# A change to a kernel

A Trainium2 kernel in Tile for eight cores. Each change is traced through the code before it is run; then its result is given, and at the end why.

## The inputs

From the reference program:

~~~python
kernel_name = 'mk_prb_d2_jaxref_r8_f4cc2d'
~~~

The reference program's inputs, by name, type and shape, before any split over the cores:

~~~text
L0_attn_hidden_states: bfloat16 [1, 1024, 512]
L0_attn_q_a_w: bfloat16 [512, 192]
L0_attn_q_a_norm_w: bfloat16 [192]
L0_attn_q_b_w: bfloat16 [192, 6144]
L0_attn_kv_a_w: bfloat16 [512, 128]
L0_attn_kv_a_norm_w: bfloat16 [64]
L0_attn_kv_b_w: bfloat16 [64, 8192]
L0_attn_o_w: bfloat16 [4096, 512]
L0_attn_idx_wq_w: bfloat16 [512, 2048]
L0_attn_idx_wk_w: bfloat16 [512, 128]
L0_attn_idx_weights_w: bfloat16 [512, 16]
L0_ffn_w1: bfloat16 [1376, 512]
L0_ffn_w3: bfloat16 [1376, 512]
L0_ffn_w2: bfloat16 [512, 1376]
L0_ffn_lora_A1: bfloat16 [16, 512]
L0_ffn_lora_B1: bfloat16 [1376, 16]
L0_ffn_lora_A3: bfloat16 [16, 512]
L0_ffn_lora_B3: bfloat16 [1376, 16]
L0_ffn_lora_A2: bfloat16 [16, 1376]
L0_ffn_lora_B2: bfloat16 [512, 16]
L1_attn_Wq: bfloat16 [512, 512]
L1_attn_Wkv: bfloat16 [512, 256]
L1_attn_Wo: bfloat16 [512, 512]
L1_attn_bo: bfloat16 [512]
L1_ffn_inter_w: bfloat16 [512, 2048]
L1_ffn_inter_b: bfloat16 [2048]
L1_ffn_output_w: bfloat16 [2048, 512]
L1_ffn_output_b: bfloat16 [512]
~~~

## The kernel

This version passes the check below. Parts that the changes do not touch are left out, as marked.

~~~python
from statistics import NormalDist
import ml_dtypes
import numpy as np
import concourse.bass as bass
from concourse import mybir
BF = mybir.dt.bfloat16
F32 = mybir.dt.float32
H16 = mybir.dt.float16
A = mybir.AluOpType
AF = mybir.ActivationFunctionType
AX = mybir.AxisListType
ALL = ("core_a", "core_b", "hbm")
RG = [list(range(8))]
NI = 5
WIN = 20.0
Q0 = [0, 16, 32, 48, 64, 64, 96, 96]
CH = [(0,), (1,), (2,), (3,), (4, 5), (6, 7)]
def input_shard_spec():
    return {
        "L0_attn_q_b_w": (None, ALL),
        "L0_attn_kv_b_w": (None, ALL),
        "L0_attn_o_w": (ALL, None),
        "L0_ffn_w1": (ALL, None),
        "L0_ffn_w3": (ALL, None),
        "L0_ffn_w2": (ALL, None),
        "L0_ffn_lora_B1": (ALL, None),
        "L0_ffn_lora_B3": (ALL, None),
        "L0_ffn_lora_B2": (ALL, None),
    }
def _tables():
    p = np.arange(128)
    bft = np.zeros((8, 128, 1024 + 16 + 128), np.float32)
    f32t = np.zeros((8, 128, 160), np.float32)
    nd = NormalDist()
    inv = 1.0 / 10000.0 ** (np.arange(0, 64, 2, dtype=np.float32) / 64)
    for c in range(8):
        pos = 128 * (p // 16) + 16 * c + p % 16
        k = np.arange(1024)
        bft[c, :, 0:1024] = np.where(k[None, :] <= pos[:, None], 0.0, -1e30)
        bft[c, :, 1024:1040] = (p[:, None] <= 16 * c + np.arange(16)[None, :]).astype(np.float32)
        ang = pos[:, None].astype(np.float32) * inv[None, :].astype(np.float32)
        cs, sn = np.cos(ang), np.sin(ang)
        tab = np.concatenate([cs, cs, -sn, sn], 1)
        bft[c, :, 1040:1168] = tab
        f32t[c, :, 0:128] = tab
        for i in range(128):
            n = float(max(pos[i] + 1, 129))
            z = nd.inv_cdf(1.0 - min(127.5 / n, 0.97))
            f32t[c, i, 128] = 1.0 / (128.0 * (i // 16 + 1))
            f32t[c, i, 129] = z
            f32t[c, i, 130] = 1.0 / (n * nd.pdf(z))
        f32t[c, :, 131:131 + NI + 1] = WIN * 2.0 ** -np.arange(0, NI + 1)
        f32t[c, :, 140:148] = np.arange(8)
    n8 = np.arange(128)
    mg = np.zeros((128, 16, 32), np.float32)
    for g in range(16):
        for q in range(32):
            mg[:, g, q] = (q == 8 * (g % 4) + n8 % 8)
    cb = np.concatenate([np.eye(128, dtype=np.float32), mg.reshape(128, 512)], 1)
    b16 = ml_dtypes.bfloat16
    return bft.astype(b16), f32t, cb.astype(b16)
def kernel(tc, ins, outs):
    nc = tc.nc
    PE, V, S, G, SY = nc.tensor, nc.vector, nc.scalar, nc.gpsimd, nc.sync
    out = outs[0]
    bft_np, f32t_np, cb_np = _tables()
    d_bft = nc.inline_tensor(bft_np, name="tab_bf")
    d_f32 = nc.inline_tensor(f32t_np, name="tab_f32")
    d_cb = nc.inline_tensor(cb_np, name="tab_c")
    def I(n):
        return ins[n][tuple(slice(None) for _ in ins[n].shape)]
    with tc.sbuf_pool(name="sb", bufs=1) as sb, tc.psum_pool(name="pS", bufs=2) as pS, tc.psum_pool(name="pA", bufs=4) as pA, tc.manual_schedule():
        TAGS = {"wiq": "big", "evo": "big", "wf2": "big", "ew13": "big2", "wf1": "big2", "eq0": "e8a", "wo1": "e8a", "eq1": "e8b", "wqP": "e8b",
                "QT": "e8c", "Wg": "wg", "mvo": "wg", "eO": "e8c", "qpe": "f4a", "eB": "f4a", "q1": "f4b", "KV1": "f4b", "q2": "f4c", "V1": "f4c", "iqT": "P2", "hT": "wp",
                "w13": "f4e", "OT": "f4e", "mw13": "f3a", "gl": "f3a", "lA2": "f3b", "gT": "f3b", "jf": "f4g", "QT1": "f4g", "ixs": "f4h", "O1T": "f4h", "O1": "w2", "mB": "ikrow", "O0": "f4g",
                "sl1": "w2", "mw2": "kb", "bi": "wo0", "bo2": "kb", "wkv1": "lA", "bft": "f5", "wq1": "f5", "ixb": "f2a", "x1": "f2a", "jb": "f2b", "mask": "f2b",
                "xn": "f1a", "x2": "f1a", "mq0": "f1b", "xn1": "f1b", "mq1": "f1c", "x1T": "f1c", "x1h": "mk", "maskT": "mk", "gx": "e8c"}
        def t(shape, dt, name, tag=None, bufs=None):
            kw = {}
            tag = tag or TAGS.get(name)
            if tag:
                kw["tag"] = tag
            if bufs:
                kw["bufs"] = bufs
            return sb.tile(shape, dt, name=name, **kw)
        def psA(name="psa"):
            return pA.tile([128, 512], F32, name=name, tag="a")
        def psS(name="pss"):
            return pS.tile([128, 2, 512], F32, name=name, tag="s")
        def cpy(e, o, i):
            if e is S:
                S.activation(o, i, AF.Copy)
            else:
                e.tensor_copy(o, i)
        pid = SY.partition_id()
        xo = t([128, 512], BF, "xo")
        xsrc = I("L0_attn_hidden_states")[0].rearrange("(m c t) d -> c m t d", m=8, c=8)
        SY.dma_start(out=xo[:], in_=xsrc[bass.ds(pid, 1)])
        cb = t([128, 640], BF, "cb")
        S.dma_start(out=cb[:], in_=d_cb[:, :])
        ident = cb[:, 0:128]
        wp = t([128, 4, 448], BF, "wp")
        wiw = t([128, 4, 16], BF, "wiw")
# ... lines 104 to 107 left out
        S.dma_start(out=wp[:, :, 128:256], in_=I("L0_attn_idx_wk_w").rearrange("(k p) n -> p k n", p=128))
        SY.dma_start(out=wp[:, :, 0:128], in_=I("L0_attn_kv_a_w").rearrange("(k p) n -> p k n", p=128))
        S.dma_start(out=wiw[:], in_=I("L0_attn_idx_weights_w").rearrange("(k p) n -> p k n", p=128))
        SY.dma_start(out=wp[:, :, 256:448], in_=I("L0_attn_q_a_w").rearrange("(k p) n -> p k n", p=128))
        f32t = t([128, 160], F32, "f32t")
        SY.dma_start(out=f32t[:], in_=d_f32[:, :, :][bass.ds(pid, 1)])
        wiq = t([128, 4, 2048], BF, "wiq")
        wiqs = I("L0_attn_idx_wq_w").rearrange("(k p) n -> p k n", p=128)
        for b in range(4):
            SY.dma_start(out=wiq[:, :, 512 * b:512 * b + 512], in_=wiqs[:, :, 512 * b:512 * b + 512])
        w13 = t([86, 2, 2, 512], BF, "w13")
        lA = t([16, 2, 512], BF, "lA")
        lB = t([86, 2, 2, 16], BF, "lB")
        for i, n in enumerate(["L0_ffn_w1", "L0_ffn_w3"]):
            SY.dma_start(out=w13[:, i], in_=I(n).rearrange("(a p) d -> p a d", p=86))
        lA2 = t([16, 1376], BF, "lA2")
        lB2 = t([64, 16], BF, "lB2")
        w2 = t([64, 1376], BF, "w2")
        SY.dma_start(out=w2[:], in_=I("L0_ffn_w2"))
        qb0 = t([128, 768], BF, "qb0")
        qb1 = t([64, 768], BF, "qb1")
# ... lines 129 to 132 left out
        G.dma_start(out=qb0[:], in_=I("L0_attn_q_b_w")[0:128, :])
        G.dma_start(out=qb1[:], in_=I("L0_attn_q_b_w")[128:192, :])
        G.dma_start(out=kb[:], in_=I("L0_attn_kv_b_w"))
        G.dma_start(out=nq0[:], in_=I("L0_attn_q_a_norm_w")[0:128].unsqueeze(1))
        G.dma_start(out=nq1[:], in_=I("L0_attn_q_a_norm_w")[128:192].unsqueeze(1))
        G.dma_start(out=nkv[:], in_=I("L0_attn_kv_a_norm_w").unsqueeze(1))
# ... lines 139 to 141 left out
        G.dma_start(out=lA2[:], in_=I("L0_ffn_lora_A2"))
        G.dma_start(out=lB2[:], in_=I("L0_ffn_lora_B2"))
        bft = t([128, 1168], BF, "bft")
        SY.dma_start(out=bft[:], in_=d_bft[:, :, :][bass.ds(pid, 1)])
        cbias = bft[:, 0:1024]
        wo0 = t([128, 4, 512], BF, "wo0")
        SY.dma_start(out=wo0[:], in_=I("L0_attn_o_w").rearrange("(h p) n -> p h n", p=128))
        ones = t([128, 128], BF, "ones")
        G.memset(ones[:], 1.0)
        cap = t([128, 1], F32, "cap")
        G.memset(cap[:], 3e38)
        G.memset(cap[0:16, :], -1e29)
        zero16 = t([128, 272], BF, "zero16")
        G.memset(zero16[:], 0.0)
# ... lines 156 to 158 left out
        G.tensor_copy(wie[:].rearrange("p k n e -> p (k n) e"), wiw[:].rearrange("p k n -> p (k n)").unsqueeze(2).broadcast_to([128, 64, 8]))
        def allgather(dst, src, stream):
            with tc.collective(replica_groups=RG, shared_outs=[dst], sems=1, stream=stream) as cc:
                (rs,) = cc.sems
                inc = cc.remote_dma_broadcast_einops(dst, src, remote_sem=rs, repeat="R p f -> S p R f")
                cc.wait_inc(rs, inc, acquire=[dst])
        def ln_stats(x, tag):
            st = t([128, 6], F32, "st" + tag)
            mv = t([128, 2], F32, "mv" + tag)
            r = t([128, 2], F32, "r" + tag)
            V.bn_stats(st[:], x)
            V.bn_aggr(mv[:], st[:])
            S.activation(r[:, 0:1], mv[:, 1:2], AF.Sqrt, bias=eps[:])
            V.reciprocal(r[:, 1:2], r[:, 0:1])
            return mv[:, 0:1], r[:, 1:2]
        def rms(x, n, tag):
            j = t([128, n], BF, "rj" + tag)
            r = t([128, 3], F32, "rr" + tag)
            S.activation(j[:], x, AF.Square, accum_out=r[:, 0:1])
            S.activation(r[:, 1:2], r[:, 0:1], AF.Sqrt, scale=1.0 / n, bias=eps[:])
            V.reciprocal(r[:, 2:3], r[:, 1:2])
            return r[:, 2:3]
        def transpose4(src, dst, e=V):
            ps = psA()
            for k in range(4):
                PE.matmul(ps[:, 128 * k:128 * k + 128], lhsT=src[:, 128 * k:128 * k + 128], rhs=ident, start=True, stop=True)
            cpy(e, dst[:].rearrange("p k q -> p (k q)"), ps[:])
# ... lines 186 to 190 left out
        def heat(n):
            pw = psS("pw")
            for i in range(n):
                PE.matmul(pw[:, 0, 0:272], lhsT=zero16[:, 0:128], rhs=zero16[:], start=True, stop=True)
        def heatA(n):
            pw = psA("pw")
            for i in range(n):
                PE.matmul(pw[:, 0:272], lhsT=zero16[:, 0:128], rhs=zero16[:], start=True, stop=True)
# ... lines 199 to 234 left out
        def iq_head(hq):
            ps = psA()
            for hh in range(4):
                h = 4 * hq + hh
                for k in range(4):
                    for i, xx in enumerate((xnT, xlT)):
                        PE.matmul(ps[:, 128 * hh:128 * hh + 128], lhsT=wiq[:, k, 128 * h:128 * h + 128], rhs=xx[:, k, :], start=k + i == 0, stop=k + i == 4)
            return ps
        def iq_evac(hq, ps):
            pv = ps[:].rearrange("p (h g e) -> p g h e", h=4, e=8)
            hs = slice(4 * hq, 4 * hq + 4)
            S.activation(iqT[:, 0, :, hs, :], pv, AF.Copy)
            V.tensor_tensor(iqT[:, 1, :, hs, :], pv, iqT[:, 0, :, hs, :], A.subtract)
        p0 = iq_head(0)
        ps = psA()
# ... lines 250 to 257 left out
        ps = psA()
# ... lines 259 to 266 left out
        ps = psA()
# ... lines 268 to 283 left out
        ps = psA()
# ... lines 285 to 288 left out
        for src, dst in ((qb0, mq0), (qb1, mq1)):
# ... lines 290 to 303 left out
        ps = psA()
# ... lines 305 to 312 left out
        KTL = t([128, 8, 128], H16, "KTL")
        KTP = t([128, 8, 128], H16, "KTP")
# ... lines 315 to 323 left out
        RB = [t([128, 4, 1024], F32, "RB%d" % i, tag="P%d" % i) for i in range(2)]
        slot = [0]
        def score(g, eng):
# ... lines 327 to 336 left out
            R = RB[(slot[0] // 4) % 2][:, slot[0] % 4, 0:n]
# ... lines 338 to 344 left out
        def wsum(batch):
            for b in range(2):
                for g, R in batch:
                    gb = g // 4
                    nn = min(512, 128 * (g // 2 + 1) - 512 * b)
                    if nn <= 0:
                        continue
                    PE.matmul(ix[b][32 * gb:32 * gb + 32, 0:nn], lhsT=Wg[:, g, :], rhs=R[:, 512 * b:512 * b + nn], start=False, stop=False, tile_position=(0, 32 * gb), skip_group_check=True)
# ... lines 353 to 355 left out
        def lora_t():
            ps = psA()
            for i in range(2):
                for a in range(2):
                    PE.matmul(ps[0:16, 172 * i + 86 * a:172 * i + 86 * a + 86], lhsT=lB[:, i, a, :], rhs=ident[0:86, 0:86], start=True, stop=True)
            PE.matmul(ps[0:16, 344:408], lhsT=lB2[:], rhs=ident[0:64, 0:64], start=True, stop=True)
            S.activation(lBT[:].rearrange("p a b -> p (a b)"), ps[0:16, 0:344], AF.Copy, scale=2.0)
            S.activation(lB2T[:], ps[0:16, 344:408], AF.Copy, scale=2.0)
        def w13_piece(i, kp):
            ps = psA()
            for kk in range(2):
                k = 2 * kp + kk
                o = 172 * kk
                ks = slice(128 * k, 128 * k + 128)
                PE.matmul(ps[:, o:o + 172], lhsT=lA[:, i, ks], rhs=lBT[:, i, :], start=True, stop=False, skip_group_check=True)
                for a in range(2):
                    PE.matmul(ps[:, o + 86 * a:o + 86 * a + 86], lhsT=w13[:, i, a, ks], rhs=ident[0:86, 0:86], start=False, stop=True, skip_group_check=True)
            cpy(V if kp else S, mw13[:, i, 2 * kp:2 * kp + 2, :].rearrange("p k o -> p (k o)"), ps[:, 0:344])
        mw2 = t([128, 11, 64], H16, "mw2")
        S.activation(mw2[:, 10, :], ident[:, 0:64], AF.Copy, scale=0.0)
        def w2_piece(c):
            a0, a1 = ((0, 8), (8, 11))[c]
            ps = psA()
            for a in range(a0, a1):
                n = min(128, 1376 - 128 * a)
                o = ps[0:n, 64 * (a - a0):64 * (a - a0) + 64]
                PE.matmul(o, lhsT=lA2[:, 128 * a:128 * a + n], rhs=lB2T[:], start=True, stop=False, skip_group_check=True)
                PE.matmul(o, lhsT=w2[:, 128 * a:128 * a + n], rhs=ident[0:64, 0:64], start=False, stop=True, skip_group_check=True)
            if c == 0:
                S.activation(mw2[:, 0:8, :].rearrange("p a b -> p (a b)"), ps[:], AF.Copy)
            else:
                S.activation(mw2[:, 8:10, :].rearrange("p a b -> p (a b)"), ps[:, 0:128], AF.Copy)
                S.activation(mw2[0:96, 10, :], ps[0:96, 128:192], AF.Copy)
        ew13 = t([128, 8, 2, 4, 172], H16, "ew13")
        ew2 = t([128, 8, 11, 64], H16, "ew2")
        def w13_ag():
            allgather(ew13[:].rearrange("p r a b c -> p r (a b c)"), mw13[:].rearrange("p a b c -> p (a b c)"), "W13")
            allgather(ew2[:].rearrange("p r a b -> p r (a b)"), mw2[:].rearrange("p a b -> p (a b)"), "W2")
        C2b = bft[:, 1040:1104]
        S2b = bft[:, 1104:1168]
# ... lines 396 to 398 left out
        def qpe_mm():
            for c in range(4):
                ps = psA()
                o3 = ps[:].rearrange("p (r b) -> p r b", r=2)
                PE.matmul(o3, lhsT=qlT0[:], rhs=eq0[:, 2 * c:2 * c + 2, 1, :], start=True, stop=False)
                PE.matmul(o3, lhsT=qlT1[:], rhs=eq1[:, 2 * c:2 * c + 2, 1, :], start=False, stop=True)
                S.activation(qpe[:, 8 * c:8 * c + 8, :].rearrange("p h d -> p (h d)"), ps[:], AF.Copy)
        def rope():
            for c in range(2):
                hs = slice(16 * c, 16 * c + 16)
                V.tensor_tensor(q1[:, hs], qpe[:, hs], C2b.unsqueeze(1).broadcast_to([128, 16, 64]), A.mult)
                V.tensor_tensor(q2[:, hs, 0:32], qpe[:, hs, 32:64], S2b[:, 0:32].unsqueeze(1).broadcast_to([128, 16, 32]), A.mult)
                V.tensor_tensor(q2[:, hs, 32:64], qpe[:, hs, 0:32], S2b[:, 32:64].unsqueeze(1).broadcast_to([128, 16, 32]), A.mult)
                V.tensor_tensor(q1[:, hs], q1[:, hs], q2[:, hs], A.add)
        QT = t([128, 2, 16, 128], H16, "QT")
        def qt(hg, e=S):
            psl = psA("psl")
            psp = psA("psp")
            for p_ in range(4):
                c, o = 2 * hg + p_ // 2, 128 * (p_ % 2)
                sl = slice(128 * p_, 128 * p_ + 128)
                PE.matmul(psl[:, sl], lhsT=eq0[:, c, 0, o:o + 128], rhs=qlT0[:], start=True, stop=False)
                PE.matmul(psl[:, sl], lhsT=eq1[:, c, 0, o:o + 128], rhs=qlT1[:], start=False, stop=True)
                h = 8 * hg + 2 * p_
                PE.matmul(psp[:, sl], lhsT=q1[:, h:h + 2, :].rearrange("p h d -> p (h d)"), rhs=ident, start=True, stop=True)
            for i_, p_ in enumerate((psl, psp)):
                cpy(e, QT[:, i_, 4 * hg:4 * hg + 4, :].rearrange("p h q -> p (h q)"), p_[:])
        Vt = t([128, 8, 65], H16, "Vt")
        batches = [[15, 11, 7, 3], [14, 10, 6, 2], [13, 9, 5, 1], [12, 8, 4, 0]]
        pieces = {(0, 0): lora_t, (0, 2): lambda: w13_piece(0, 0), (0, 3): lambda: w13_piece(0, 1), (1, 2): lambda: w13_piece(1, 0),
                  (1, 3): lambda: w13_piece(1, 1), (2, 2): lambda: w2_piece(0), (2, 3): lambda: w2_piece(1)}
        prev = None
        for bi_, gs_ in enumerate(batches):
            cur = []
            for gi, g in enumerate(gs_):
                cur.append((g, score(g, (V, S, V, S)[gi] if bi_ % 2 else (S, V, S, V)[gi])))
                if gi == 1 and prev:
                    wsum(prev)
# ... lines 437 to 443 left out
                w13_ag()
        ps = psA()
        for j in range(8):
            PE.matmul(ps[:, 64 * j:64 * j + 64], lhsT=KTL[0:64, j, :], rhs=ident[0:64, 0:64], start=True, stop=True)
        S.activation(Vt[:, :, 0:64], ps[:].rearrange("p (j c) -> p j c", j=8), AF.Copy)
        G.memset(Vt[:, :, 64:65], 1.0)
        wsum(prev)
        x = t([128, 1024], F32, "ixs")
        xb = t([128, 1024], BF, "ixb")
        jb = t([128, 1024], BF, "jb")
        jf = t([128, 1024], F32, "jf")
        sm = t([128, 32], F32, "sm")
        for b in range(2):
            hb = slice(512 * b, 512 * b + 512)
            S.activation(jf[:, hb], ix[b][:], AF.Copy, accum_out=sm[:, b:b + 1])
            V.tensor_tensor(xb[:, hb], ix[b][:], cbias[:, hb], A.add)
        for b in range(2):
            hb = slice(512 * b, 512 * b + 512)
            S.activation(jf[:, hb], ix[b][:], AF.Square, accum_out=sm[:, 2 + b:3 + b])
            V.tensor_tensor(x[:, hb], ix[b][:], cbias[:, hb], A.add)
        def topk():
            V.tensor_tensor(sm[:, 4:6], sm[:, 0:4:2], sm[:, 1:4:2], A.add)
            V.tensor_scalar(sm[:, 4:6], sm[:, 4:6], f32t[:, 128:129], None, A.mult)
            V.scalar_tensor_tensor(sm[:, 6:7], sm[:, 4:5], sm[:, 4:5], sm[:, 5:6], A.mult, A.subtract)
            S.activation(sm[:, 7:8], sm[:, 6:7], AF.Sqrt, scale=-1.0, bias=eps[:])
            tt = t([128, 1], F32, "tt")
            V.scalar_tensor_tensor(tt[:], sm[:, 7:8], f32t[:, 129:130], sm[:, 4:5], A.mult, A.add)
            D = t([128, NI + 1], F32, "Dt")
            V.tensor_scalar(jb[:], xb[:], tt[:], 0.0, A.is_ge, A.add, accum_out=sm[:, 8:9])
            V.tensor_tensor(sm[:, 9:10], sm[:, 7:8], f32t[:, 130:131], A.mult)
            V.tensor_scalar(D[:], f32t[:, 131:131 + NI + 1], sm[:, 9:10], None, A.mult)
            V.tensor_scalar(sm[:, 8:9], sm[:, 8:9], -127.5, sm[:, 9:10], A.add, A.mult)
            V.tensor_tensor(tt[:], tt[:], sm[:, 8:9], A.add)
            for i in range(NI):
                V.tensor_scalar(jb[:], xb[:], tt[:], 0.0, A.is_ge, A.add, accum_out=sm[:, 5:6])
                V.tensor_scalar(sm[:, 6:7], sm[:, 5:6], 127.5, 0.5, A.is_ge, A.subtract)
                V.scalar_tensor_tensor(tt[:], D[:, i:i + 1], sm[:, 6:7], tt[:], A.mult, A.add)
            V.scalar_tensor_tensor(sm[:, 7:8], D[:, NI:NI + 1], 1.05, tt[:], A.mult, A.add)
            V.tensor_scalar(jb[:], xb[:], sm[:, 7:8], 0.0, A.is_ge, A.add, accum_out=sm[:, 8:9])
            V.scalar_tensor_tensor(jf[:], jb[:], -2e30, x[:], A.mult, A.add)
            V.max(sm[:, 16:24], jf[:])
            V.tensor_scalar(sm[:, 9:10], sm[:, 8:9], -1.0, 127.0, A.mult, A.add)
            V.scalar_tensor_tensor(sm[:, 24:32], f32t[:, 140:148], sm[:, 9:10], sm[:, 16:24], A.is_equal, A.mult, accum_out=sm[:, 10:11])
            V.tensor_scalar(sm[:, 11:12], sm[:, 10:11], cap[:], -1e29, A.min, A.max)
            mask = t([128, 1024], BF, "mask")
            V.tensor_scalar(mask[:], x[:], sm[:, 11:12], None, A.is_ge)
            return mask
        PT3 = [t([128, 2, 8, 4, 128], BF, "PT%d" % i, tag="P%d" % i) for i in range(3)]
        for i in (2, 0, 1):
            for j in range(1, 8):
                G.memset(PT3[i][:, :, j, :, 0:16 * j], 0.0)
        PH = [PT3[2], PT3[0], PT3[1], PT3[2]]
        qt(0)
        mask = topk()
        heat(14)
        def spack(ps, js):
            if len(js) == 1:
                w = 128 - Q0[js[0]]
                return [[ps[:, u, 0:4 * w].rearrange("p (h q) -> p h q", h=4) for u in range(2)]]
            w = 128 - Q0[js[0]]
            return [[ps[:, u, 4 * ji * w:4 * (ji + 1) * w].rearrange("p (h q) -> p h q", h=4) for u in range(2)] for ji in range(2)]
        def expall(P, ci, ps, scale):
            js = CH[ci]
            w = 128 - Q0[js[0]]
            if len(js) == 1:
                S.activation(P[:, :, js[0], :, Q0[js[0]]:128], ps[:, :, 0:4 * w].rearrange("p u (h q) -> p u h q", h=4), AF.Exp, scale=scale)
            else:
                S.activation(P[:, :, js[0]:js[0] + 2, :, Q0[js[0]]:128].rearrange("p u j h q -> p u (j h) q"),
                             ps[:, :, 0:8 * w].rearrange("p u (x q) -> p u x q", q=w), AF.Exp, scale=scale)
        def s0(hg, ci):
            ps = psS()
            pk = spack(ps, CH[ci])
            for ji, j in enumerate(CH[ci]):
                for i_, kk in enumerate((KTL, KTP)):
                    for u in range(2):
                        us = slice(64 * u, 64 * u + 64)
                        PE.matmul(pk[ji][u], lhsT=kk[us, j, :], rhs=QT[us, i_, 4 * hg:4 * hg + 4, Q0[j]:128], start=i_ == 0, stop=i_ == 1, tile_position=(64 * u, 0))
            expall(PH[hg], ci, ps, 192.0 ** -0.5)
        gl = t([128, 1376], H16, "gl")
        sl1 = t([128, 2, 344], F32, "sl1", tag="w2")
        def ffn0(c):
            p1 = psA("p1")
            p3 = psA("p3")
            for i, p_ in enumerate((p1, p3)):
                for k in range(4):
                    PE.matmul(p_[:, 0:344].rearrange("p (r o) -> p r o", r=2), lhsT=xnT[:, k, :], rhs=ew13[:, 2 * c:2 * c + 2, i, k, :], start=k == 0, stop=k == 3)
            cs = slice(344 * c, 344 * c + 344)
            S.activation(sl1[:, c % 2], p1[:, 0:344], AF.Tanh, scale=0.5)
            V.scalar_tensor_tensor(sl1[:, c % 2], sl1[:, c % 2], 1.0, p1[:, 0:344], A.add, A.mult)
            V.scalar_tensor_tensor(gl[:, cs], sl1[:, c % 2], 0.5, p3[:, 0:344], A.mult, A.mult)
        gT = t([128, 11, 128], H16, "gT")
        def gtr(c):
            a0, a1 = ((0, 4), (4, 8), (8, 11))[c]
            ps = psA()
            for a in range(a0, a1):
                n = min(128, 1376 - 128 * a)
                PE.matmul(ps[0:n, 128 * (a - a0):128 * (a - a0) + 128], lhsT=gl[:, 128 * a:128 * a + n], rhs=ident, start=True, stop=True)
            if c < 2:
                S.activation(gT[:, a0:a1, :].rearrange("p a b -> p (a b)"), ps[:], AF.Copy)
            else:
                S.activation(gT[:, 8:10, :].rearrange("p a b -> p (a b)"), ps[:, 0:256], AF.Copy)
                S.activation(gT[0:96, 10, :], ps[0:96, 256:384], AF.Copy)
        evo = t([128, 8, 2, 512], H16, "evo")
        def prep_vo():
            mvo = t([128, 2, 512], H16, "mvo")
            for pr in range(2):
                ps = psA()
                for hh in range(2):
                    PE.matmul(ps[64 * hh:64 * hh + 64, :], lhsT=kbT[:, 2 * pr + hh, 1, :], rhs=wo0[:, 2 * pr + hh, :], start=True, stop=True, tile_position=(0, 64 * hh))
                S.activation(mvo[:, pr, :], ps[:], AF.Copy)
            allgather(evo[:].rearrange("p r a b -> p r (a b)"), mvo[:].rearrange("p a b -> p (a b)"), "VO")
        for ci in range(6):
# ... lines 556 to 569 left out
        for b in range(2):
            ps = psA()
            for jj in range(4):
                j = 4 * b + jj
                PE.matmul(ps[:, 128 * jj:128 * jj + 128], lhsT=mask[:, 128 * j:128 * j + 128], rhs=ident, start=True, stop=True)
            cpy(V, maskT[:, 4 * b:4 * b + 4, :].rearrange("p j q -> p (j q)"), ps[:])
        def maskmul(hg):
            for j in range(8):
                e = G if j in (3, 6, 7) else V
                pv = PH[hg][:, :, j, :, Q0[j]:128]
                q_ = Q0[j]
                mv_ = maskT[:, j, q_:128].unsqueeze(1).unsqueeze(1).broadcast_to([128, 2, 4, 128 - q_])
                e.tensor_tensor(pv, pv, mv_, A.mult)
        O0 = t([128, 32, 64], H16, "O0")
        OT = t([128, 16, 128], H16, "OT")
        den = t([128, 2, 32], F32, "den")
        def pv0(hu):
            hg, u = hu // 2, hu % 2
            po = psA("po")
            for hh in range(4):
                for j in range(8):
                    PE.matmul(po[:, 65 * hh:65 * hh + 65], lhsT=PH[hg][:, u, j, hh], rhs=Vt[:, j, :], start=j == 0, stop=j == 7, skip_group_check=True)
            return po
        def norm0(hu, po):
            po3 = po[:, 0:260].rearrange("p (h c) -> p h c", h=4)
            h4 = slice(8 * (hu // 2) + hu % 2, 8 * (hu // 2) + 8, 2)
            V.reciprocal(den[:, 0, h4], po3[:, :, 64])
            V.tensor_tensor(O0[:, h4, :], po3[:, :, 0:64], den[:, 0, h4].unsqueeze(2).broadcast_to([128, 4, 64]), A.mult)
        def ot0(hg):
            ps = psA()
            for a in range(4):
                PE.matmul(ps[:, 128 * a:128 * a + 128], lhsT=O0[:, 8 * hg + 2 * a:8 * hg + 2 * a + 2, :].rearrange("p h c -> p (h c)"), rhs=ident, start=True, stop=True)
            S.activation(OT[:, 4 * hg:4 * hg + 4, :].rearrange("p a q -> p (a q)"), ps[:], AF.Copy)
        s0(2, 0)
        s0(2, 1)
        maskmul(0)
        s0(2, 2)
        ffn0(1)
        s0(2, 3)
        s0(2, 4)
        s0(2, 5)
        pa = pv0(0)
        pb = pv0(1)
        maskmul(1)
        s0(3, 0)
        s0(3, 1)
        norm0(0, pa)
        norm0(1, pb)
        maskmul(2)
        ffn0(2)
        s0(3, 2)
        s0(3, 3)
        pa = pv0(2)
        pb = pv0(3)
        ot0(0)
        norm0(2, pa)
        norm0(3, pb)
        s0(3, 4)
        s0(3, 5)
        ffn0(3)
        maskmul(3)
        pa = pv0(4)
        pb = pv0(5)
        ot0(1)
        norm0(4, pa)
        norm0(5, pb)
        gtr(0)
        gtr(1)
        gtr(2)
        y0 = psA("y0")
        def evo_mm(a0, a1, first, last):
            for a in range(a0, a1):
                PE.matmul(y0[:], lhsT=OT[:, a, :], rhs=evo[:, a // 2, a % 2, :], start=first and a == a0, stop=last and a == a1 - 1)
        evo_mm(0, 8, True, False)
        pa = pv0(6)
        pb = pv0(7)
        ot0(2)
        norm0(6, pa)
        norm0(7, pb)
        for a in range(11):
            n = min(128, 1376 - 128 * a)
            PE.matmul(y0[:].rearrange("p (r o) -> p r o", r=8), lhsT=gT[0:n, a, :], rhs=ew2[0:n, :, a, :], start=False, stop=False)
        ot0(3)
        evo_mm(8, 12, False, False)
        evo_mm(12, 16, False, True)
        heat(12)
        S.activation(dum[:], eps[:], AF.Sqrt)
        x1 = t([128, 512], F32, "x1")
        V.tensor_tensor(x1[:], y0[:], xo[:], A.add)
        wkv1 = t([128, 4, 256], BF, "wkv1")
        SY.dma_start(out=wkv1[:], in_=I("L1_attn_Wkv").rearrange("(k p) n -> p k n", p=128))
        wq1 = t([128, 4, 512], BF, "wq1")
        SY.dma_start(out=wq1[:], in_=I("L1_attn_Wq").rearrange("(k p) n -> p k n", p=128))
        bi = t([4, 4, 128], BF, "bi")
        SY.dma_start(out=bi[:], in_=I("L1_ffn_inter_b").rearrange("(c f n) -> f c n", f=4, n=128))
        bo2 = t([1, 2, 512], BF, "bo2")
        SY.dma_start(out=bo2[:, 0, :], in_=I("L1_attn_bo").unsqueeze(0))
        SY.dma_start(out=bo2[:, 1, :], in_=I("L1_ffn_output_b").unsqueeze(0))
        wo1 = t([128, 4, 512], BF, "wo1")
        SY.dma_start(out=wo1[:], in_=I("L1_attn_Wo").rearrange("(k p) n -> p k n", p=128))
        wf1 = t([128, 4, 2048], BF, "wf1")
        SY.dma_start(out=wf1[:], in_=I("L1_ffn_inter_w").rearrange("(k p) n -> p k n", p=128))
        wf2 = t([128, 16, 512], BF, "wf2")
        SY.dma_start(out=wf2[:], in_=I("L1_ffn_output_w").rearrange("(k p) n -> p k n", p=128))
        wqP = t([128, 4, 8, 4, 32], BF, "wqP")
        G.memset(wqP[:].rearrange("p a b c d -> p (a b c d)"), 0.0)
        for k in range(4):
            for a in range(2):
                G.tensor_copy(wqP[:, k, 4 * a:4 * a + 4, :, 0:16],
                              wq1[:, k, 256 * a:256 * a + 256].rearrange("p (g r d) -> p r g d", g=4, r=4))
        G.tensor_scalar(bi[:], bi[:], 0.5, None, A.mult)
        V1 = t([128, 8, 8, 17], H16, "V1")
        G.memset(V1[:, :, :, 16:17], 1.0)
        mu1, rstd1 = ln_stats(x1[:], "1")
        xn1 = t([128, 512], H16, "xn1")
        V.tensor_scalar(xn1[:], x1[:], mu1, rstd1, A.subtract, A.mult)
        x1T = t([128, 4, 128], H16, "x1T")
        x1h = t([128, 4, 128], H16, "x1h")
        ps = psA()
        for k in range(4):
            PE.matmul(ps[:, 128 * k:128 * k + 128], lhsT=xn1[:, 128 * k:128 * k + 128], rhs=ident, start=True, stop=True)
        V.tensor_copy(x1T[:].rearrange("p k q -> p (k q)"), ps[:])
        heat(5)
        S.activation(x1h[:].rearrange("p k q -> p (k q)"), ps[:], AF.Copy, scale=0.5)
        S.activation(dum[:], eps[:], AF.Exp)
        ps = psA()
        for a in range(2):
            for k in range(4):
                PE.matmul(ps[:, 128 * a:128 * a + 128], lhsT=wkv1[:, k, 128 * a:128 * a + 128], rhs=x1T[:, k, :], start=k == 0, stop=k == 3)
        mB = t([128, 256], H16, "mB")
        V.tensor_copy(mB[:], ps[:, 0:256])
        eB = t([128, 8, 256], H16, "eB")
        allgather(eB[:], mB[:], "B")
        QT1 = t([128, 8, 128], H16, "QT1")
        for a in range(2):
            ps = psA()
            for r in range(4):
                for k in range(4):
                    PE.matmul(ps[:, 128 * r:128 * r + 128], lhsT=wqP[:, k, 4 * a + r].rearrange("p g d -> p (g d)"), rhs=x1T[:, k, :], start=k == 0, stop=k == 3)
            V.tensor_copy(QT1[:, 4 * a:4 * a + 4, :].rearrange("p a b -> p (a b)"), ps[:])
        hT = t([128, 16, 128], H16, "hT")
        gx = t([128, 2, 512], F32, "gx")
        gv, gs = gx[:, 0, :], gx[:, 1, :]
        fps = [None]
        def ffn1(F):
            c, f = F // 4, F % 4
            if f == 0:
                fps[0] = psA()
                PE.matmul(fps[0][:].rearrange("p (f q) -> p f q", f=4), lhsT=bi[:, c, :], rhs=ident[0:4, 0:4].unsqueeze(2).broadcast_to([4, 4, 128]), start=True, stop=False, skip_group_check=True)
            ps = fps[0]
            for k in range(4):
                PE.matmul(ps[:, 128 * f:128 * f + 128], lhsT=wf1[:, k, 128 * F:128 * F + 128], rhs=x1h[:, k, :], start=False, stop=k == 3, skip_group_check=True)
            return ps
        def gelu_a(ps):
            S.activation(gs, ps[:], AF.Square)
            V.scalar_tensor_tensor(gv, gs, 1.0 / (4 * 0.044715), ps[:], A.add, A.mult)
        def gelu_t():
            S.activation(gs, gv, AF.Tanh, scale=8 * 0.044715 * (2.0 / np.pi) ** 0.5)
        def gelu_b(c, ps):
            V.scalar_tensor_tensor(hT[:, 4 * c:4 * c + 4, :].rearrange("p a b -> p (a b)"), gs, 1.0, ps[:], A.add, A.mult)
        for F in range(4):
            ps = ffn1(F)
# ... lines 732 to 736 left out
        heat(6)
        KV1 = t([128, 2, 8, 128], H16, "KV1")
        for a in range(2):
            V.tensor_copy(KV1[:, a].rearrange("p j (r t) -> p j r t", t=16), eB[:, :, 128 * a:128 * a + 128].rearrange("p r (j t) -> p j r t", t=16))
        gelu_b(0, ps)
        gelu_a(pu)
        U = [PT3[0], PT3[1], PT3[2], PT3[0]]
        def s1(i, ci):
            a, pr = i // 2, i % 2
            ps = psS()
            pk = spack(ps, CH[ci])
            for ji, j in enumerate(CH[ci]):
                for u in range(2):
                    g = 2 * pr + u
                    gs = slice(32 * g, 32 * g + 16)
                    PE.matmul(pk[ji][u], lhsT=KV1[gs, a, j, :], rhs=QT1[gs, 4 * a:4 * a + 4, Q0[j]:128], start=True, stop=True, tile_position=(32 * g, 0))
            expall(U[i], ci, ps, 0.25)
            for j in CH[ci]:
# ... lines 755 to 757 left out
        def v1(a):
            for b in range(2):
                ps = psA()
                for jj in range(4):
                    PE.matmul(ps[:, 128 * jj:128 * jj + 128], lhsT=KV1[:, a, 4 * b + jj, :], rhs=ident, start=True, stop=True)
                V.tensor_copy(V1[:, 4 * b:4 * b + 4, 4 * a:4 * a + 4, 0:16], ps[:].rearrange("p (j g d) -> p j g d", j=4, g=4)[:, :, :, 16:32])
        O1 = t([128, 512], H16, "O1")
        O1T = t([128, 4, 128], H16, "O1T")
        def pv1(i, h8s):
            a, pr = i // 2, i % 2
            for h8 in h8s:
                hh = 8 * pr + h8
                for j in range(8):
                    PE.matmul(pos[a][:, 17 * hh:17 * hh + 17], lhsT=U[i][:, h8 // 4, j, h8 % 4], rhs=V1[:, j, 4 * a + hh // 4, :], start=j == 0 and a == 0, stop=j == 7, skip_group_check=True)
        def norm1(a, po):
            po3 = po[:, 0:272].rearrange("p (h c) -> p h c", h=16)
            h16 = slice(16 * a, 16 * a + 16)
            V.reciprocal(den[:, 1, h16], po3[:, :, 16])
            V.tensor_tensor(O1[:, 256 * a:256 * a + 256].rearrange("p (h c) -> p h c", h=16), po3[:, :, 0:16], den[:, 1, h16].unsqueeze(2).broadcast_to([128, 16, 16]), A.mult)
        y1 = psA("y1")
        pos = [None, None]
        def ffn2(f):
            PE.matmul(y1[:], lhsT=hT[:, f, :], rhs=wf2[:, f, :], start=False, stop=False)
        for i in range(2):
            PE.matmul(y1[:], lhsT=ones[0:1, :], rhs=bo2[:, i, :], start=i == 0, stop=False)
        def heat1(n):
            for _ in range(n):
                PE.matmul(y1[:, 0:272], lhsT=zero16[:, 0:128], rhs=zero16[:], start=False, stop=False)
        for ci in range(6):
            s1(0, ci)
# ... lines 788 to 793 left out
                gelu_b(2, ps)
            if ci in (1, 2):
                v1(ci - 1)
            if ci > 1:
                ffn1(4 + 2 * ci)
                ps = ffn1(5 + 2 * ci)
                if ci % 2:
                    gelu_a(ps)
        pos[0] = psA("poa")
        for i in range(1, 3):
            for ci in range(6):
                s1(i, ci)
                if i == 1 and ci == 0:
                    gelu_t()
                    gelu_b(3, ps)
                for f in range(8 * ci // 6, 8 * (ci + 1) // 6):
                    ffn2(8 * (i - 1) + f)
                heat1(1 if i == 2 or ci > 3 else 3)
                pv1(i - 1, range(8 * ci // 6, 8 * (ci + 1) // 6))
        norm1(0, pos[0])
        pos[1] = psA("pob")
        PE.matmul(pos[1][:, 0:272], lhsT=ident, rhs=zero16[:], start=True, stop=False, skip_group_check=True)
        def pvj(ci):
            for j in CH[ci]:
                for h8 in range(8):
                    hh = 8 + h8
                    PE.matmul(pos[1][:, 17 * hh:17 * hh + 17], lhsT=U[3][:, h8 // 4, j, h8 % 4], rhs=V1[:, j, 4 + hh // 4, :], start=False, stop=j == 7, skip_group_check=True)
        ps = psA()
        for ci in range(6):
            s1(3, ci)
            heat1(3)
            pv1(2, range(8 * ci // 6, 8 * (ci + 1) // 6))
            if ci == 1:
                for k in range(2):
                    PE.matmul(ps[:, 128 * k:128 * k + 128], lhsT=O1[:, 128 * k:128 * k + 128], rhs=ident, start=True, stop=True)
                V.tensor_copy(O1T[:, 0:2].rearrange("p k q -> p (k q)"), ps[:, 0:256])
            if ci == 3:
                for r in range(2):
                    PE.matmul(y1[:], lhsT=O1T[:, r, :], rhs=wo1[:, r, :], start=False, stop=False)
            if ci > 1:
                pvj(ci - 2)
        heat1(2)
        pvj(4)
        pvj(5)
        norm1(1, pos[1])
        ps = psA()
        for k in range(2, 4):
            PE.matmul(ps[:, 128 * k:128 * k + 128], lhsT=O1[:, 128 * k:128 * k + 128], rhs=ident, start=True, stop=True)
        V.tensor_copy(O1T[:, 2:4].rearrange("p k q -> p (k q)"), ps[:, 256:512])
        for r in range(2, 4):
            PE.matmul(y1[:], lhsT=O1T[:, r, :], rhs=wo1[:, r, :], start=False, stop=r == 3)
        x2 = t([128, 512], BF, "x2")
        V.tensor_tensor(x2[:], y1[:], x1[:], A.add)
        eO = t([128, 8, 512], BF, "eO")
        allgather(eO[:], x2[:], "O")
        osrc = out[0].rearrange("(m c t) d -> m t c d", m=8, c=8)
        for m in range(8):
            (SY if m % 2 else S).dma_start(out=osrc[m], in_=eO[16 * m:16 * m + 16, :, :])
~~~

## The check

Each version is built for the chip and then run in the instruction-level simulator with its race detector on. The run must end, and the outputs must be finite and agree with the reference within bounds. A version can fail by a data race, a semaphore race, a deadlock, NaN or inf, wrong values, a read of memory that it has not written, or a refusal by the build. The simulator fills memory that was never written with NaN and refuses most reads of bytes that still belong to an earlier tile. Tile gives a tile its slot at its first write; tiles of one tag take their slots in the order in which the code first writes them, while other ready work may be reordered; a deadlock over slots is found when the kernel is built. The race detector takes semaphore waits and drains, with what follows from them, as order. Queue order serves between TensorE's matmuls and transposes, except in the row-tile case below; on another engine it does not order a compute instruction's write after an earlier compute instruction's read, whatever the distance. It also counts as data races, when nothing orders them, two engines on one PSUM bank and 32-partition quadrant, reads included; two matmuls from different row tiles of one tiling mode into one bank and quadrant; and two Pool instructions in which different Q7 cores both read or both write the same 16 partitions, the cores being counted from each operand's start partition. A wait on an engine's compute instruction covers its earlier compute instructions. Most reads of SBUF or PSUM bytes last written under another tensor's name are refused, padding included.

## Change 1, to the kernel above

~~~diff
--- before.py
+++ after.py
@@ -51,6 +51,7 @@
             f32t[c, i, 130] = 1.0 / (n * nd.pdf(z))
         f32t[c, :, 131:131 + NI + 1] = WIN * 2.0 ** -np.arange(0, NI + 1)
         f32t[c, :, 140:148] = np.arange(8)
+        f32t[c, :, 148] = np.minimum(pos + 1, 128)
     n8 = np.arange(128)
     mg = np.zeros((128, 16, 32), np.float32)
     for g in range(16):
@@ -486,7 +487,7 @@
             V.scalar_tensor_tensor(sm[:, 24:32], f32t[:, 140:148], sm[:, 9:10], sm[:, 16:24], A.is_equal, A.mult, accum_out=sm[:, 10:11])
             V.tensor_scalar(sm[:, 11:12], sm[:, 10:11], cap[:], -1e29, A.min, A.max)
             mask = t([128, 1024], BF, "mask")
-            V.tensor_scalar(mask[:], x[:], sm[:, 11:12], None, A.is_ge)
+            V.tensor_scalar(mask[:], x[:], sm[:, 11:12], 0.0, A.is_ge, A.add, accum_out=sm[:, 12:13])
             return mask
         PT3 = [t([128, 2, 8, 4, 128], BF, "PT%d" % i, tag="P%d" % i) for i in range(3)]
         for i in (2, 0, 1):
@@ -496,6 +497,43 @@
         qt(0)
         mask = topk()
         heat(14)
+        okt = t([128, 40], F32, "okt")
+        ok1 = t([128, 1], BF, "ok1")
+        bad = t([1, 2], mybir.dt.int32, "bad")
+        def guard(layer):
+            dn = den[:, layer, :]
+            V.tensor_scalar(okt[:, 0:32], dn, 1e-30, None, A.is_ge)
+            V.scalar_tensor_tensor(okt[:, 0:32], dn, 1e30, okt[:, 0:32], A.is_le, A.mult, accum_out=okt[:, 32:33])
+            if layer == 0:
+                V.tensor_tensor(okt[:, 33:34], sm[:, 12:13], f32t[:, 148:149], A.is_equal)
+                V.scalar_tensor_tensor(ok1[:], okt[:, 32:33], 31.5, okt[:, 33:34], A.is_ge, A.mult)
+            else:
+                V.tensor_scalar(ok1[:], okt[:, 32:33], 31.5, None, A.is_ge)
+            pg = psA("pg")
+            PE.matmul(pg[0:1, 0:1], lhsT=ok1[:], rhs=ones[:, 0:1], start=True, stop=True)
+            V.tensor_scalar(bad[:, layer:layer + 1], pg[0:1, 0:1], 127.5, None, A.is_lt)
+            return nc.values_load(bad[0:1, layer:layer + 1], min_val=0, max_val=1)
+        def slow_views(P):
+            M = P[:].rearrange("p u j h q -> p (u j h q)")
+            return (M[:, 0:2048].bitcast(F32), M[:, 2048:4096].bitcast(F32), M[:, 4096:6144].bitcast(F32),
+                    M[:, 6144:7168].bitcast(H16), M[:, 7168:8192].bitcast(H16))
+        def slow_head(scores, bias, Sx, E, ET, vals, nv, scale, dst):
+            ps = psS("psx")
+            scores(ps)
+            V.tensor_tensor(Sx, ps[:].rearrange("p a b -> p (a b)"), bias, A.add)
+            V.tensor_reduce(sm[:, 24:25], Sx, axis=AX.X, op=A.max)
+            V.tensor_scalar(sm[:, 25:26], sm[:, 24:25], -scale, None, A.mult)
+            S.activation(E, Sx, AF.Exp, scale=scale, bias=sm[:, 25:26])
+            for b in range(2):
+                pt = ps[:, b, :]
+                for jj in range(4):
+                    PE.matmul(pt[:, 128 * jj:128 * jj + 128], lhsT=E[:, 512 * b + 128 * jj:512 * b + 128 * jj + 128], rhs=ident, start=True, stop=True)
+                V.tensor_copy(ET[:, 512 * b:512 * b + 512], pt)
+            po = ps[:, 0, :]
+            for j in range(8):
+                PE.matmul(po[:, 0:nv + 1], lhsT=ET[:, 128 * j:128 * j + 128], rhs=vals(j), start=j == 0, stop=j == 7)
+            V.reciprocal(sm[:, 26:27], po[:, nv:nv + 1])
+            V.tensor_scalar(dst, po[:, 0:nv], sm[:, 26:27], None, A.mult)
         def spack(ps, js):
             if len(js) == 1:
                 w = 128 - Q0[js[0]]
@@ -649,9 +687,43 @@
         for a in range(11):
             n = min(128, 1376 - 128 * a)
             PE.matmul(y0[:].rearrange("p (r o) -> p r o", r=8), lhsT=gT[0:n, a, :], rhs=ew2[0:n, :, a, :], start=False, stop=False)
+        bad0 = guard(0)
         ot0(3)
         evo_mm(8, 12, False, False)
         evo_mm(12, 16, False, True)
+        with tc.If(bad0 > 0):
+            W, Mb, Sx, E, ET = slow_views(PT3[0])
+            V.tensor_copy(W, x[:])
+            for r in range(16):
+                V.max(sm[:, 16:24], W)
+                V.match_replace(W, sm[:, 16:24], W, -3e38)
+            V.tensor_scalar(W, W, -2e38, None, A.is_le)
+            V.scalar_tensor_tensor(W, x[:], -1e29, W, A.is_ge, A.mult)
+            V.tensor_scalar(Mb, W, 1e30, -1e30, A.mult, A.add)
+            O0v = O0[:].rearrange("p (a two) c -> p a two c", two=2)
+            qsl = W.bitcast(H16)[:, 0:256].rearrange("p (i q) -> p i q", i=2)
+            with tc.For_i(0, 16, 1) as pr_:
+                V.tensor_copy(qsl, QT[:, :, bass.ds(pr_, 1), :].rearrange("p i o q -> p i (o q)"))
+                for u in range(2):
+                    us = slice(64 * u, 64 * u + 64)
+                    def sc0(ps):
+                        for b in range(2):
+                            for i_, kk in enumerate((KTL, KTP)):
+                                PE.matmul(ps[:, b, :], lhsT=qsl[us, i_, :], rhs=kk[us, 4 * b:4 * b + 4, :], start=i_ == 0, stop=i_ == 1, tile_position=(64 * u, 0))
+                    slow_head(sc0, Mb, Sx, E, ET, lambda j: Vt[:, j, :], 64, 192.0 ** -0.5, O0v[:, bass.ds(pr_, 1), u, :].rearrange("p o c -> p (o c)"))
+            for c in range(2):
+                ps = psS("psx")
+                for b in range(2):
+                    for a in range(4):
+                        k = 16 * c + 8 * b + 2 * a
+                        PE.matmul(ps[:, b, 128 * a:128 * a + 128], lhsT=O0[:, k:k + 2, :].rearrange("p h c -> p (h c)"), rhs=ident, start=True, stop=True)
+                S.activation(OT[:, 8 * c:8 * c + 8, :].rearrange("p (b a) q -> p b (a q)", b=2), ps[:], AF.Copy)
+            evo_mm(0, 16, True, False)
+            for a in range(11):
+                n = min(128, 1376 - 128 * a)
+                PE.matmul(y0[:].rearrange("p (r o) -> p r o", r=8), lhsT=gT[0:n, a, :], rhs=ew2[0:n, :, a, :], start=False, stop=a == 10)
+            for j in range(1, 8):
+                G.memset(PT3[0][:, :, j, :, 0:16 * j], 0.0)
         heat(12)
         S.activation(dum[:], eps[:], AF.Sqrt)
         x1 = t([128, 512], F32, "x1")
@@ -836,12 +908,38 @@
         pvj(4)
         pvj(5)
         norm1(1, pos[1])
+        bad1 = guard(1)
         ps = psA()
         for k in range(2, 4):
             PE.matmul(ps[:, 128 * k:128 * k + 128], lhsT=O1[:, 128 * k:128 * k + 128], rhs=ident, start=True, stop=True)
         V.tensor_copy(O1T[:, 2:4].rearrange("p k q -> p (k q)"), ps[:, 256:512])
         for r in range(2, 4):
             PE.matmul(y1[:], lhsT=O1T[:, r, :], rhs=wo1[:, r, :], start=False, stop=r == 3)
+        with tc.If(bad1 > 0):
+            W, Mb, Sx, E, ET = slow_views(PT3[1])
+            SY.dma_start(out=W.bitcast(BF)[:, 0:1024], in_=d_bft[:, :, 0:1024][bass.ds(pid, 1)])
+            cb1 = W.bitcast(BF)[:, 0:1024]
+            O1v = O1[:].rearrange("p (a g r d) -> p a g r d", a=2, g=4, r=4)
+            qs1 = Mb.bitcast(H16)[:, 0:128]
+            for a in range(2):
+                with tc.For_i(0, 4, 1) as rr:
+                    V.tensor_copy(qs1, QT1[:, bass.ds(rr + 4 * a, 1), :].rearrange("p o q -> p (o q)"))
+                    for g in range(4):
+                        gs_ = slice(32 * g, 32 * g + 16)
+                        def sc1(ps):
+                            for b in range(2):
+                                PE.matmul(ps[:, b, :], lhsT=qs1[gs_, :], rhs=KV1[gs_, a, 4 * b:4 * b + 4, :], start=True, stop=True, tile_position=(32 * g, 0))
+                        slow_head(sc1, cb1, Sx, E, ET, lambda j: V1[:, j, 4 * a + g, :], 16, 0.25, O1v[:, a, g, bass.ds(rr, 1), :].rearrange("p o d -> p (o d)"))
+            ps = psS("psx")
+            for k in range(4):
+                PE.matmul(ps[:, 0, 128 * k:128 * k + 128], lhsT=O1[:, 128 * k:128 * k + 128], rhs=ident, start=True, stop=True)
+            V.tensor_copy(O1T[:].rearrange("p k q -> p (k q)"), ps[:, 0, :])
+            for i in range(2):
+                PE.matmul(y1[:], lhsT=ones[0:1, :], rhs=bo2[:, i, :], start=i == 0, stop=False)
+            for f in range(16):
+                ffn2(f)
+            for r in range(4):
+                PE.matmul(y1[:], lhsT=O1T[:, r, :], rhs=wo1[:, r, :], start=False, stop=r == 3)
         x2 = t([128, 512], BF, "x2")
         V.tensor_tensor(x2[:], y1[:], x1[:], A.add)
         eO = t([128, 8, 512], BF, "eO")
~~~

### Trace

1. The diff, hunk by hunk.
 - `_tables`: column 148 of `f32t` gets `min(pos + 1, 128)`. The table is 160 wide, and columns 0:137 and 140:148 were used.
 - `topk`: the last `tensor_scalar` gains an add stage and `accum_out=sm[:, 12:13]`.
 - New tiles `okt` [128, 40] F32, `ok1` [128, 1] BF and `bad` [1, 2] int32, plus the helpers `guard`, `slow_views` and `slow_head`. They use PSUM tag "a" (`pg`) and tag "s" (`psx`).
 - After pv0 and norm0: `guard(0)`, then a conditional block that rewrites `PT3[0]`, `O0`, `OT` and `y0`.
 - After `norm1(1, ...)`: `guard(1)`, then a conditional block that rewrites `PT3[1]`, `O1`, `O1T` and `y1`.

2. Table and mask. Does the new accumulator change the mask? `A.is_ge` gives 0 or 1 and `0.0, A.add` leaves it, in the same form as the `jb` counts. The count goes to `sm[:, 12:13]`, F32, a column that no other printed line writes. Partitions 0 to 15 hold pos = 16c + p, at most 127, so column 148 is pos + 1 there. Their `cap` of -1e29 keeps exactly the causal entries, since masked ones sit near -1e30. Partition 16 on core 0 has pos 128 and wants 128. The comparison is between small exact integers. The mask is unchanged.

3. `guard(0)` reads `den[:, 0, :]`. Are all 32 columns written? For hu = 0, `h4 = slice(0, 8, 2)` gives 0, 2, 4, 6; hu = 1 gives 1, 3, 5, 7; hu = 7 gives 25, 27, 29, 31. `norm0(7, pb)` precedes the guard, so every column exists. `okt[:, 0:32]` is written before its in-place use, column 32 comes from the accumulator, and column 33 is written just before its read. With 32 good heads the sum is 32, above 31.5.

4. The guard matmul: `lhsT=ok1[:]` [128, 1], `rhs=ones[:, 0:1]`, out [1, 1]. Both operands are bf16 and the group is start and stop in a fresh tile. The sum is 128 when all rows are good, so `is_lt 127.5` writes 0. VectorE reads one PSUM input and writes int32 to SBUF, which is legal. `bad` column 0 is written before `values_load` reads it; column 1 is written only by `guard(1)` before its own read.

5. PSUM slots. Tag "a" has four. At `guard(0)` `y0` is live; `pa` and `pb` were last read by norm0 before it. The slot for `pg` is therefore obtainable without anything later in the code. At `guard(1)`, `y1` and `pos[1]` are held, and the latter has just been read by `norm1`. Tag "s" has two slots; expall reads close the earlier ones. In layer 0's loop u = 0 and u = 1 take one `psx` each per trip, and layer 1 takes four per trip, each finished by the last `tensor_scalar` of `slow_head`. No cycle over slots is seen.

6. SBUF tags: do the later reads in the blocks collide with a next tenant? `x` ("f4h") is read in the first block; `O1T` is first written well after it. `QT` ("e8c") is read there before `gx` and `eO` are written. `evo` ("big") is read before the `wf2` DMA in code order. `O0` ("f4g") precedes `QT1`. In the second block `bo2`, `hT`, `wf2`, `wo1`, `KV1`, `V1` and `QT1` are the last tenants of their tags. New space is 160 + 2 + 8 bytes per partition before padding, a small growth.

7. Views of `PT3[0]`: 2·8·4·128 = 8192 bf16 = 16384 bytes. W, Mb and Sx take 4096 bytes each, E and ET 2048 each, sum 16384. `qsl` reuses 512 bytes of W after Mb was formed from it. `PT3[0]` was last used by hg = 1 (`pv0(2)`, `pv0(3)`) and hg = 3 uses `PT3[2]`, so nothing pending is overwritten. `U[0]` later needs zeros: the block restores 0:16j for j = 1 to 7, and expall writes from Q0[j] ≤ 16j. Coverage is complete. `PT3[1]` is last used by `pv1(1, ...)`, and nothing after the second block reads it.

8. Row tiles. `sc0` puts both banks of one `psx` on row tile 64u; u = 1 has its own tile. On slot reuse, VectorE's reads of the earlier scores stand between different row tiles. In layer 1, g = 0 to 3 alternate over two slots, each reuse behind such reads. The transposes after `sc0` need E, which needs Sx, hence completed scores. No bank race follows.

9. Arithmetic of the slow paths, if taken. Sixteen rounds of eight maxima mark 128 entries; `x >= -1e29` drops masked ones; Mb is 0 or -1e30. Softmax subtracts the row maximum, so the denominator is at least about 1. Layer 0 maps QT index pr and half u to head 2pr + u, matching `O0v`. Layer 1 has hh = 8pr + h8 = 4g + r, matching `O1v`, with values `V1[:, j, 4a + g, :]`, 17 wide. `y0` restarts with start on a = 0 and adds 16 + 11 products; `y1` restarts with two biases, 16 `ffn2` and four `wo1` products, the same set as the fast path without the zero heat terms.

10. Operand forms. `rhs=kk[us, 4 * b:4 * b + 4, :]` is [64, 4, 128] against an output [128, 512]. Printed matmuls outside the two new blocks reshape the output to match. The counts agree, 4·128 = 512, and the k order is natural. Whether the builder insists on equal rank cannot be read from the code. `O0v[...]` merges a dimension of size 1 and step 128 with 64 elements; the size-1 dimension moves no address. Register offsets appear only on VectorE operands in SBUF, while matmul operands are static copies in `qsl` and `qs1`.

11. Order around the blocks. `x1` reads `y0`, and `x2` reads `y1`, after their blocks in code order, and the collectives stay outside, so cores taking different branches still issue the same gathers. Pool memsets in the block cover all partitions from 0, so each core keeps its own 16. VectorE's DMA-fed `cb1` is tracked through the `PT3[1]` tile. How `score` forms the index values is partly left out, so whether every row counts exactly `min(pos + 1, 128)` is open; either branch gives a consistent answer.

12. Weighing. No certain fault emerged. The riskiest new access is the scratch use of `PT3[0]`, closed by the G.memset loop ending the block and by expall's range. What remains is builder strictness over the 3-D `rhs` and the conditional forms, which would be a refusal. The forecast is that the version passes.

Verdict before the run: it passes the check (chance of passing: 62 in 100).

### Result

The version passed the check.

## Why change 1 passed

A near version deadlocked:

~~~text
concourse.bass_interp.DeadlockException: Deadlock detected!
Tile ptx_1664 (needed by I-1642, BassTileLoopBlock from kernel.py::705) is waiting for a slot of tag 'a' of pool 'pA' (bufs=4); only 1 of that tag's slots is held (by y0_1474), but this control-flow block can't start until as many are free as its body uses.
If the tiles on a line above must be live at the same time, raise bufs= for their tag or give some of them another tag.
Core 0, ins I-1720, InstMatmult from kernel.py::639 deadlocked waiting for instruction I-1686, InstTensorScalarPtr from kernel.py::536 to complete in instruction I-1720
[cut]
~~~

From that version to this one:

~~~diff
--- before.py
+++ after.py
@@ -526,9 +526,9 @@
             S.activation(E, Sx, AF.Exp, scale=scale, bias=sm[:, 25:26])
             for b in range(2):
-                pt = psA("ptx")
+                pt = ps[:, b, :]
                 for jj in range(4):
                     PE.matmul(pt[:, 128 * jj:128 * jj + 128], lhsT=E[:, 512 * b + 128 * jj:512 * b + 128 * jj + 128], rhs=ident, start=True, stop=True)
-                V.tensor_copy(ET[:, 512 * b:512 * b + 512], pt[:])
-            po = psA("pox")
+                V.tensor_copy(ET[:, 512 * b:512 * b + 512], pt)
+            po = ps[:, 0, :]
             for j in range(8):
                 PE.matmul(po[:, 0:nv + 1], lhsT=ET[:, 128 * j:128 * j + 128], rhs=vals(j), start=j == 0, stop=j == 7)
@@ -712,6 +712,11 @@
                                 PE.matmul(ps[:, b, :], lhsT=qsl[us, i_, :], rhs=kk[us, 4 * b:4 * b + 4, :], start=i_ == 0, stop=i_ == 1, tile_position=(64 * u, 0))
                     slow_head(sc0, Mb, Sx, E, ET, lambda j: Vt[:, j, :], 64, 192.0 ** -0.5, O0v[:, bass.ds(pr_, 1), u, :].rearrange("p o c -> p (o c)"))
-            for hg in range(4):
-                ot0(hg)
+            for c in range(2):
+                ps = psS("psx")
+                for b in range(2):
+                    for a in range(4):
+                        k = 16 * c + 8 * b + 2 * a
+                        PE.matmul(ps[:, b, 128 * a:128 * a + 128], lhsT=O0[:, k:k + 2, :].rearrange("p h c -> p (h c)"), rhs=ident, start=True, stop=True)
+                S.activation(OT[:, 8 * c:8 * c + 8, :].rearrange("p (b a) q -> p b (a q)", b=2), ps[:], AF.Copy)
             evo_mm(0, 16, True, False)
             for a in range(11):
@@ -926,5 +931,8 @@
                                 PE.matmul(ps[:, b, :], lhsT=qs1[gs_, :], rhs=KV1[gs_, a, 4 * b:4 * b + 4, :], start=True, stop=True, tile_position=(32 * g, 0))
                         slow_head(sc1, cb1, Sx, E, ET, lambda j: V1[:, j, 4 * a + g, :], 16, 0.25, O1v[:, a, g, bass.ds(rr, 1), :].rearrange("p o d -> p (o d)"))
-            transpose4(O1, O1T)
+            ps = psS("psx")
+            for k in range(4):
+                PE.matmul(ps[:, 0, 128 * k:128 * k + 128], lhsT=O1[:, 128 * k:128 * k + 128], rhs=ident, start=True, stop=True)
+            V.tensor_copy(O1T[:].rearrange("p k q -> p (k q)"), ps[:, 0, :])
             for i in range(2):
                 PE.matmul(y1[:], lhsT=ones[0:1, :], rhs=bo2[:, i, :], start=i == 0, stop=False)
~~~

The easiest place to break was the demand for PSUM slots inside the two conditional blocks. By the message, a control-flow block can start only when as many slots of a tag are free as its body uses.

In the near version `slow_head` took `pt = psA("ptx")` and `po = psA("pox")`, tag "a" of pool `pA` (bufs=4), inside `tc.For_i(0, 16, 1)`. Per trip, two `u` passes with two `ptx` and one `pox` each make six "a" tiles. `y0` holds one slot across the loop, because it is written before it and used after it by `evo_mm(0, 16, True, False)` and by the sum into `x1`, so three can be free. The message names just this: `ptx_1664`, tag 'a', only `y0_1474` holding. With one of four slots held and the block still unable to start, the body's need as the builder counts it exceeds three. How it counts is not printed, but it cannot ask for one free slot per allocation: layer 1's loop takes four `psx` per trip from two slots and passes.

Here `pt = ps[:, b, :]` and `po = ps[:, 0, :]` reuse the `psx` tile, and the transposes use `psS("psx")` too. The blocks ask for no "a" slot, only tag "s", whose two slots no tile holds across them. The reuse within `ps` is safe: `E` needs `Sx`, whose add has read both banks, and `po` starts after `tensor_copy` has read bank 0.

On a chip. No chip run of this version is shown, and a pass in the simulator leaves that open.

The trace in hindsight. The forecast was right. Step 5 decided it, and only partly: it counted `psx` as two tiles per trip in layer 0 and four in layer 1, both correct, and step 1 had listed only `pg` under tag "a", but step 5 tested slots one by one. It did not ask how many slots the whole block needs before it starts, the rule that sank the near version.

One claim is unproven. Step 11, "either branch gives a consistent answer": taken branches rewrite `y0` from a different mask construction and softmax, which no printed result shows was run; agreement there is untested.

One claim is false, without effect on the forecast. Step 10 says that register offsets appear only on VectorE operands in SBUF, but the second block's `SY.dma_start` also takes one, `bass.ds(pid, 1)`, on its DRAM source `d_bft`.

The pass settles the doubt in step 10 about the [64, 4, 128] `rhs` against [128, 512], and the conditional forms, for the build. Step 11's count rests on the left-out `score`.

To carry over. When a change adds a Tile `If` or `For_i`, count per pool tag the tiles its body uses, capped at `bufs`, against `bufs` minus the tiles held across the block that its body does not use, since the block waits for its slots before it starts. A body that allocates `bufs` tiles of a tag or more should be taken to need every slot, which is safe only if no tile of that tag that the body does not use is held across it.
